# A change to a kernel

A Trainium2 kernel in raw Bass. Each change is traced through the code before it is run; then its result is given, and at the end why.

## The inputs

The reference program's inputs, by name, type and shape:

~~~text
x: float32 [128, 32, 128]
ctx_1024: float32 [128, 257, 128]
mask_BxS2_bk0: bool [128, 257]
mask_Bx1x1xS2_if1: int32 [128, 1, 1, 257]
L0_xattn_g1: float32 [128]
L0_xattn_b1: float32 [128]
L0_xattn_g2: float32 [128]
L0_xattn_b2: float32 [128]
L0_xattn_Wq: float32 [128, 1024]
L0_xattn_Wkv: float32 [128, 2048]
L0_xattn_Wout: float32 [1024, 128]
L0_attn_W_in: float32 [128, 128]
L0_attn_b_in: float32 [128]
L0_attn_W_gate: float32 [128, 128]
L0_attn_b_gate: float32 [128]
L0_attn_forget_lambda: float32 [128]
L0_ffn_w_gate: float32 [384, 128]
L0_ffn_w_up: float32 [384, 128]
L0_ffn_w_down: float32 [128, 384]
L1_xattn_W_q: float32 [128, 128]
L1_xattn_b_q: float32 [128]
L1_xattn_W_k: float32 [128, 128]
L1_xattn_b_k: float32 [128]
L1_xattn_W_v: float32 [128, 128]
L1_xattn_b_v: float32 [128]
L1_xattn_W_o: float32 [128, 128]
L1_xattn_b_o: float32 [128]
L1_attn_W_qkv: float32 [128, 384]
L1_attn_b_qkv: float32 [384]
L1_attn_W_proj: float32 [128, 128]
L1_attn_b_proj: float32 [128]
L1_ffn_gate_w: float32 [16, 128]
L1_ffn_w_gate_up: float32 [16, 128, 128]
L1_ffn_w_down: float32 [16, 64, 128]
L1_ffn_shared_w_gate: float32 [352, 128]
L1_ffn_shared_w_up: float32 [352, 128]
L1_ffn_shared_w_down: float32 [128, 352]
L1_ffn_shared_gate_w: float32 [1, 128]
~~~

## The kernel

This version passes the check below. Parts that the changes do not touch are left out, as marked.

~~~python
from contextlib import ExitStack
import numpy as np
import concourse.bass as bass
from concourse import mybir
F32 = mybir.dt.float32
BF16 = mybir.dt.bfloat16
F32R = mybir.dt.float32r
U8 = mybir.dt.uint8
I32 = mybir.dt.int32
ALU = mybir.AluOpType
ACT = mybir.ActivationFunctionType
AX = mybir.AxisListType
ABSMAX = bass.bass_isa.ReduceOp.absmax
ds = bass.ds
P = 128
B, L, D = 128, 32, 128
N_CTX = 257
TOK = B * L
TILES = TOK // P
BPT = P // L
CH = 512
CHUNKS = TOK // CH
H = 16
DH0 = 64
DH1 = D // H
GROUPS = 4
HG = H // GROUPS
# ... lines 28 to 37 left out
E_N, E_FF = 16, 64
PAIRS = E_N // 2
PARTS = 3
SH_FF = 352
SH_BLOCKS = [(0, 128), (128, 128), (256, 96)]
HI, LO = 0, 1
PASSES = ((LO, HI), (HI, LO), (HI, HI))
even = lambda n: n + n % 2
# ... lines 46 to 106 left out
        z_ready, turned, copied = k.sem(f"{name}_z_ready"), k.sem(f"{name}_turned"), k.sem(f"{name}_copied")
# ... lines 108 to 139 left out
def setup(k, io):
    nc = k.nc
    keep = k.keep
    sb = lambda name, shape, dt=F32: keep.enter_context(nc.sbuf_tensor(name, shape, dt))
    k.x = sb("x", [P, TILES * D])
    k.stats = sb("stats", [P, TILES + 1, 6])
    k.ident = sb("ident", [P, P])
# ... lines 147 to 149 left out
    k.zero = sb("zero", [P, 1])
    k.head_of_feature = sb("head_of_feature", [P, H])
    k.head_in_group4 = sb("head_in_group4", [P, BPT * HG])
    k.group_of_feature = sb("group_of_feature", [GROUPS, P])
# ... lines 154 to 162 left out
    k.wq1, k.wk1, k.wv1, k.wo1 = (sb(n, [P, P]) for n in ("wq1T", "wk1T", "wv1T", "wo1T"))
# ... lines 164 to 168 left out
    ROWS = 12
    k.cols = sb("cols", [P, ROWS])
    (k.b_in, k.b_gate, k.lam, k.bq1, k.bk1, k.bv1, k.bq2, k.bk2, k.bv2, k.g2c, k.b2c, k.shg) = (
        k.cols[:, j:j + 1] for j in range(ROWS))
    k.xattn0_weights = ExitStack()
    k.A, k.U = (k.xattn0_weights.enter_context(nc.sbuf_tensor(n, [P, H, P], F32)) for n in ("A", "U"))
    with ExitStack() as stack:
        tb = lambda name, shape, dt=F32: stack.enter_context(nc.sbuf_tensor(name, shape, dt))
        rows = tb("rows", [ROWS, D])
# ... lines 178 to 193 left out
        turned, copied = k.sem("weights_turned"), k.sem("weights_copied")
        stats_ready = k.sem("x_stats_ready")
        rows_ready, mask_ready, mask_stored = k.sem("shared_gate_row"), k.sem("mask_ready"), k.sem("mask_stored")
        first = [(wkv0[:], io["L0_xattn_Wkv"]), (wq0[:], io["L0_xattn_Wq"]),
                 (wout0[:], io["L0_xattn_Wout"].rearrange("(p r) d -> r p d", r=P))]
# ... lines 199 to 232 left out
        half = lambda t, h: t[DH0 * (h % 2):DH0 * (h % 2 + 1), h // 2, :]
# ... lines 234 to 351 left out
def wait(eng, sem, count):
    if not isinstance(count, int) or count > 0:
        eng.wait_ge(sem, count)
def wait_apart(k, eng, sem, count):
    eng.wait_ge(sem, count)
    eng.sem_inc(k.passed, 1)
# ... lines 358 to 365 left out
def live(g, j, ahead, n=B):
    return not isinstance(g, int) or 0 <= 8 * g + j + ahead < n
# ... lines 368 to 370 left out
    k.tailT = stack.enter_context(nc.sbuf_tensor("tailT", [P, B], F32))
# ... lines 372 to 377 left out
        z2_ready, turned, copied = k.sem("lat_z2_ready"), k.sem("lat_turned"), k.sem("lat_copied")
        scaled, affine_ready, stored = k.sem("lat_scaled"), k.sem("lat_affine_ready"), [k.sem(f"lat_stored{u}") for u in range(2)]
        tail_z, tail_scaled, tail_turned, tail_stored = (k.sem(f"ctx_tail_{n}") for n in ("z", "scaled", "turned", "stored"))
# ... lines 381 to 453 left out
        sb = lambda name, shape, dt=F32: stack.enter_context(nc.sbuf_tensor(name, shape, dt))
        psum = lambda name: stack.enter_context(nc.psum_tensor(name, [P, CH], F32))
        sem = k.sem
        raw = sb("a_raw", [P, 8, 2, D])
# ... lines 458 to 463 left out
        kept = sb("a_kept", [P, 2, BPT, N_CTX], BF16)
        bias = sb("a_bias", [P, 8, KEYS0])
        qT = sb("a_qT", [P, 2, 2, BPT, H, L], F32R)
        neg = sb("a_neg", [P, GROUPS, KEYS0])
        nmax = sb("a_nmax", [P, 2, GROUPS])
        prob = sb("a_prob", [P, 2, GROUPS, KEYS0])
        rsum, rinv = sb("a_rsum", [P, 2, GROUPS]), sb("a_rinv", [P, 2, GROUPS])
        probT = sb("a_probT", [P, 3, CH])
        oT = sb("a_oT", [P, H, P])
        score_ps, turn_ps = [psum("a_score0"), psum("a_score1")], [psum("a_turn0"), psum("a_turn1")]
        out_ps, ctx_ps, q_ps, proj_ps = psum("a_out"), psum("a_ctx"), psum("a_q"), psum("a_proj")
        raw_loaded = [sem(f"a_raw_loaded{j}") for j in range(8)]
        kept_loaded = [sem(f"a_kept_loaded{u}") for u in range(2)]
        tail_loaded = [sem(f"a_tail_loaded{u}") for u in range(2)]
        stats_ready, mv_ready, var_ready, rstd_ready = sem("a_stats_ready"), sem("a_mv_ready"), sem("a_var_ready"), sem("a_rstd_ready")
        z_ready, scaled, xn_ready = sem("a_z_ready"), sem("a_scaled"), sem("a_xn_ready")
        ctx_turned, xnT_hi, xnT_ready, keys_hi, keys_ready = (sem(f"a_{n}") for n in ("ctx_turned", "xnT_hi", "xnT_ready", "tile_keys_hi", "tile_keys_ready"))
        q_ready, q_hi, q_copied = sem("a_q_ready"), sem("a_q_hi"), sem("a_q_copied")
        scored, masked, exped, rinv_ready, prob_ready = (sem(f"a_{n}") for n in ("scored", "masked", "exped", "rinv_ready", "prob_ready"))
        turned, probT_ready = [sem(f"a_turned{n}") for n in range(3)], [sem(f"a_probT_ready{n}") for n in range(3)]
        out_ready, oT_ready, proj_ready, x_added = (sem(f"a_{n}") for n in ("out_ready", "oT_ready", "proj_ready", "x_added"))
        zeroed = sem("a_zeroed")
        x_stats_ready = sem("a_x_stats_ready")
        LEAD, LAG = 5, 1
        TKEYS = (P, P, TAIL0)
        def tile_of(g, j, ahead=0):
            return g * 2 + (j + ahead) // 4
# ... lines 491 to 501 left out
                def load_kept(t, u):
                    sp.dma_start(kept[:, u], k.keep0[ds(t * BPT, BPT), :].unsqueeze(0).broadcast_to([P, BPT, N_CTX]))\
                        .then_inc(kept_loaded[u], 16)
# ... lines 505 to 563 left out
                def mask(g, j, grp):
                    s, n, par = g * 8 + j, (j + 1) % 8, (j + 1) % 2
                    if n % 4 == 0 and grp == 0:
                        dve.wait_ge(keys_ready, tile_of(g, j, 1) + 1)
                    wait_apart(k, dve, scored, s * 4 + (5 + grp))
                    nc.vector.tensor_tensor_reduce(
                        out=neg[:, grp, :], in0=score_ps[grp % 2][:, 0:KEYS0], in1=bias[:, n, :], scale=-DH0 ** -0.5,
                        scalar=3.4e38, op0=ALU.add, op1=ALU.min, accum_out=nmax[:, par, grp:grp + 1]).then_inc(masked, 1)
# ... lines 572 to 631 left out
                def exp(g, j, grp):
                    s, par = g * 8 + j, (j + 1) % 2
                    act.wait_ge(masked, s * 4 + (5 + grp))
                    nc.scalar.activation(prob[:, par, grp, :], neg[:, grp, :], ACT.Exp, bias=nmax[:, par, grp:grp + 1],
                                         scale=-1.0, accum_out=rsum[:, par, grp:grp + 1]).then_inc(exped, 1)
# ... lines 637 to 667 left out
                def score(g, j, grp):
                    s, n, un, bn = g * 8 + j, (j + 1) % 8, (j + 1) // 4 % 2, (j + 1) % 4
                    if grp == 0:
                        pe.wait_ge(xnT_ready, s + 2)
                        if bn == 0:
                            pe.wait_ge(keys_ready, tile_of(g, j, 1) + 1)
                            pe.wait_ge(q_copied, tile_of(g, j, 1) * 4 + 4)
                    wait(pe, masked, s * 4 + (3 + grp))
                    for p, (a, c) in enumerate(PASSES):
                        last = nc.tensor.matmul(score_ps[grp % 2][:, 0:even(KEYS0)], qT[:, a, un, bn, 4 * grp:4 * grp + 4, :],
                                                xnT[:, c, n, :], start=(p == 0), stop=(p == len(PASSES) - 1))
                    last.then_inc(scored, 1)
                def turn(g, j, kt):
                    s, m = g * 8 + j, TKEYS[kt]
                    if kt == 0:
                        pe.wait_ge(prob_ready, s + 1)
                        wait(pe, probT_ready[2], s)
                    if kt == 2:
                        wait_apart(k, pe, probT_ready[0], s + 1)
                    for grp in range(GROUPS):
                        last = nc.tensor.transpose(turn_ps[kt % 2][0:m, grp * P:(grp + 1) * P],
                                                   prob[:, j % 2, grp, kt * P:kt * P + m], k.ident[:])
                    last.then_inc(turned[kt], 1)
                def values(g, j, kt):
                    s, m = g * 8 + j, TKEYS[kt]
                    pe.wait_ge(probT_ready[kt], s + 1)
                    if kt == 0:
                        wait(pe, oT_ready, s)
                    if kt == 2 and j % 4 == 0:
                        pe.wait_ge(tail_loaded[j // 4], (g + 1) * 32)
                    lhsT = xn[:, j, kt, :] if kt < 2 else tail[:, j, :]
                    last = nc.tensor.matmul(out_ps[:], lhsT, probT[0:m, kt, :], start=(kt == 0), stop=(kt == 2))
                    if kt == 2:
                        last.then_inc(out_ready, 1)
# ... lines 702 to 748 left out
        sb = lambda name, shape: stack.enter_context(nc.sbuf_tensor(name, shape, F32))
        psum = lambda name: stack.enter_context(nc.psum_tensor(name, [P, CH], F32))
        sem = k.sem
        yT = sb("r_yT", [P, TOK])
# ... lines 753 to 756 left out
        in_ps, rec_ps = [psum("r_in0"), psum("r_in1")], [psum("r_rec0"), psum("r_rec1")]
# ... lines 758 to 810 left out
        squared, rooted, beta_ready, drive_ready, cleared, scanned, turned, added = (
            sem(f"r_{n}") for n in ("squared", "rooted", "beta_ready", "drive_ready", "cleared", "scanned", "turned", "added"))
# ... lines 813 to 916 left out
def ffn0(k, io):
    nc = k.nc
    with ExitStack() as stack:
        sb = lambda name, shape: stack.enter_context(nc.sbuf_tensor(name, shape, F32))
        sem = k.sem
        yT = sb("f_yT", [P, TOK])
# ... lines 923 to 930 left out
        with ExitStack() as st:
# ... lines 932 to 940 left out
            with nc.Block() as block:
# ... lines 942 to 995 left out
                def _(pool):
                    with pool.Fori(0, CHUNKS) as c:
                        cols = ds(c * CH, CH)
# ... lines 999 to 1113 left out
        down_ps, turn_ps = ([stack.enter_context(nc.psum_tensor(f"f_{n}{u}", [P, CH], F32)) for u in range(2)] for n in ("down", "turn"))
        x_stats_ready, o_scaled, o_quantised, down_done, down_copied, turned, added = (
            sem(f"f_{n}") for n in ("x_stats_ready", "o_scaled", "o_quantised", "down_done", "down_copied", "turned", "added"))
        with nc.Block() as block:
            @block.scalar
            def _(act):
                def scale_o(c):
                    o = up[:, :, ds(c * CH, CH)]
                    nc.scalar.activation(o, o, ACT.Identity, bias=k.rne[:], scale=o_inv).then_inc(o_scaled, 1)
                def two_chunks(c, more):
                    for u in range(2):
# ... lines 1125 to 1128 left out
                        nc.scalar.activation(part[:, u, 0:CH], down_ps[u][:], ACT.Copy).then_inc(down_copied, 1)
# ... lines 1130 to 1137 left out
            def _(dve):
# ... lines 1139 to 1142 left out
                def two_chunks(c, more):
                    for u in range(2):
# ... lines 1145 to 1148 left out
                        nc.vector.tensor_tensor(xc, turn_ps[u][:], xc, ALU.add).then_inc(added, 1)
# ... lines 1150 to 1161 left out
            def _(pe):
# ... lines 1163 to 1167 left out
                                                start=(j == 0), stop=(j == FB0 - 1))
                    last.then_inc(down_done, 1)
                with pe.Fori(0, CHUNKS // 2) as g:
                    c = g * 2
                    down(c, 0)
                    down(c, 1)
                    for u in range(2):
                        pe.wait_ge(down_copied, c + (u + 2))
                        pe.wait_ge(added, c + 1)
                        for j in range(4):
                            last = nc.tensor.transpose(turn_ps[u][:, j * P:(j + 1) * P], part[:, u, j * P:(j + 1) * P], k.ident[:])
                        last.then_inc(turned, 1)
def xattn1(k, io):
    nc = k.nc
# ... lines 1182 to 1188 stand in the diff
            layer_norm_T(k, "b_ln", yT)
# ... lines 1190 to 1197 stand in the diff
                def _(sp):
                    sp.dma_start(tail[:], io["ctx_1024"][:, N_CTX - 1, :]).then_inc(tail_loaded, 16)
                    sp.wait_ge(v_copied, 1)
                    sp.dma_start(k.v_tail_dram, v_tail[:]).then_inc(v_stored, 16)
                    sp.wait_ge(v_stored, 16)
                @block.tensor
                def _(pe):
                    def queries(c):
                        for u in range(2):
                            pe.wait_ge(copied, c + (u + 1))
                            nc.tensor.matmul(q_ps[u][:], k.wq1[:], yT[:, ds((c + u) * CH, CH)], start=True, stop=True)\
                                .then_inc(projected, 1)
                    queries(0)
                    queries(2)
                    pe.wait_ge(tail_loaded, 16)
                    nc.tensor.transpose(tail_ps[:], tail[:], k.ident[:]).then_inc(tail_turned, 1)
                    pe.wait_ge(tail_ready, 1)
                    nc.tensor.matmul(v_ps[:], tailT[:], k.wv1[:], start=True, stop=True).then_inc(v_done, 1)
                    with pe.Fori(2, CHUNKS // 2) as g:
                        queries(g * 2)
                @block.scalar
                def _(act):
                    act.sem_inc(copied, 2)
                    with act.Fori(0, CHUNKS // 2) as g:
# ... lines 1222 to 1231 stand in the diff
                    dve.wait_ge(tail_turned, 1)
# ... lines 1233 to 1513 stand in the diff
        step(t // 4, t % 4)
    with eng.Fori(1, TILES // 4 - 2) as g:
        for u in range(4):
            step(g, u)
    for t in range(TILES - 8, TILES + lag):
        step(t // 4, t % 4)
def live_tile(g, u, ahead):
    return not isinstance(g, int) or 0 <= 4 * g + u + ahead < TILES
def attn1(k, io):
    nc = k.nc
    sem = k.sem
    POOL_HEADS = 12
    with ExitStack() as stack:
        sb = lambda name, shape, dt=F32: stack.enter_context(nc.sbuf_tensor(name, shape, dt))
        psum = lambda name: stack.enter_context(nc.psum_tensor(name, [P, CH], F32))
        mean, rstd = ln_stats(k, stack, "s_ln")
        z, y = sb("s_z", [P, 2, D]), sb("s_y", [P, 4, BPT, HG, L])
        q, keys = sb("s_q", [P, 2, P]), sb("s_keys", [P, 2, P])
        spread = sb("s_spread", [P, 2, BPT, H, L])
        v = sb("s_v", [P, 4, BPT, D])
        shifted, expd = sb("s_shifted", [P, 2, H, L]), sb("s_expd", [P, 2, H, L])
        rmax, rsum, rinv = sb("s_rmax", [P, H]), sb("s_rsum", [P, H]), sb("s_rinv", [P, 2, H])
        probT, out, oT = sb("s_probT", [P, GROUPS, P]), sb("s_out", [P, 2, D]), sb("s_oT", [P, P])
        query_row, mask_row = sb("s_query_row", [L, P], BF16), sb("s_mask_row", [L, H, L], BF16)
        y_ps, qk_ps, v_ps, turn_ps, out_ps, proj_ps = (psum(f"s_{n}_ps") for n in ("y", "qk", "v", "turn", "out", "proj"))
        score_ps = [psum("s_score0"), psum("s_score1")]
        rows_ready, z_ready, y_turned, y_ready, qk_done, q_ready, keys_ready, spread_pool, spread_act, v_done, v_ready, biased = (
            sem(f"s_{n}") for n in ("rows_ready", "z_ready", "y_turned", "y_ready", "qk_done", "q_ready", "keys_ready", "spread_pool",
                                    "spread_act", "v_done", "v_ready", "biased"))
        scored, max_ready, shift_ready, exped, sum_ready, rinv_ready, turned, probT_ready = (
            sem(f"s_{n}") for n in ("scored", "max_ready", "shift_ready", "exped", "sum_ready", "rinv_ready", "turned", "probT_ready"))
        out_done, out_ready, out_turned, oT_ready, proj_done, x_added = (
            sem(f"s_{n}") for n in ("out_done", "out_ready", "out_turned", "oT_ready", "proj_done", "x_added"))
        x_stats_ready = sem("s_x_stats_ready")
        LEAD, LAG = 5, 2
        row_wide = lambda a, n: a.unsqueeze(2).broadcast_to([P, H, n])
        with nc.Block() as block:
            @block.gpsimd
            def _(pool):
                def step(g, u):
                    t = g * 4 + u
                    if live_tile(g, u, 2):
                        n = u % 2
                        wait(pool, keys_ready, t + 3)
                        wait(pool, scored, t + 1)
                        nc.gpsimd.tensor_tensor(
                            spread[:, n, :, 0:POOL_HEADS, :],
                            keys[:, n].rearrange("p (b l) -> p b l", l=L).unsqueeze(2).broadcast_to([P, BPT, POOL_HEADS, L]),
                            k.head_of_feature[:, 0:POOL_HEADS].unsqueeze(1).unsqueeze(3).broadcast_to([P, BPT, POOL_HEADS, L]),
# ... lines 1563 to 1567 left out
                run_tiles(pool, step, LEAD, LAG)
# ... lines 1569 to 1615 left out
            def _(act):
                def step(g, u):
# ... lines 1618 to 1622 left out
                    if live_tile(g, u, 2):
# ... lines 1624 to 1626 left out
                        for h in range(POOL_HEADS, H):
                            last = nc.scalar.activation(spread[:, n, :, h, :], keys[:, n].rearrange("p (b l) -> p b l", l=L), ACT.Copy,
                                                        scale=k.head_of_feature[:, h:h + 1])
# ... lines 1630 to 1650 left out
            def _(pe):
                def step(g, u):
# ... lines 1653 to 1657 left out
                    if live_tile(g, u, 1):
# ... lines 1659 to 1663 left out
                        nc.tensor.matmul(score_ps[n][:], query_row[:], mask_row[:].rearrange("p h l -> p (h l)"), start=True, stop=False,
                                         skip_group_check=True)
                        for b in range(BPT):
                            rows = slice(b * L, (b + 1) * L)
# ... lines 1668 to 1694 left out
                    if live_tile(g, u, 0):
# ... lines 1696 to 1698 left out
                        for grp in range(GROUPS):
                            for b in range(BPT):
                                rows = slice(b * L, (b + 1) * L)
                                cols = slice(grp * HG * DH1, (grp + 1) * HG * DH1)
                                last = nc.tensor.matmul(out_ps[rows, cols], probT[:, grp, rows], v[:, u, b, cols], start=True, stop=True,
                                                        skip_group_check=True)
# ... lines 1705 to 1709 left out
        last = nc.tensor.matmul(out, w(a), x(b), start=(start and n == 0), stop=(stop and n == len(PASSES) - 1))
    return last
def moe_routing(k, yT, y, combT, share, sh_row, weights, loads):
    nc = k.nc
    sem = k.sem
    GRP = CH // P
    with ExitStack() as stack:
        sb = lambda name, shape, dt=F32: stack.enter_context(nc.sbuf_tensor(name, shape, dt))
        psum = lambda name: stack.enter_context(nc.psum_tensor(name, [P, CH], F32))
        logitT = sb("mr_logitT", [E_N, 2, CH])
        logits, rest, marked, first, second = (sb(f"mr_{n}", [P, TILES, E_N]) for n in ("logits", "rest", "marked", "first", "second"))
# ... lines 1721 to 1726 left out
        routed, copied, turned, gathered, y_hi, y_lo, loaded, w_hi, w_lo = (
            sem(f"mr_{n}") for n in ("routed", "copied", "turned", "gathered", "y_hi", "y_lo", "loaded", "w_hi", "w_lo"))
# ... lines 1729 to 1737 left out
                def turn(c, u):
                    pe.wait_ge(gathered, c + (u + 1))
                    wait_apart(k, pe, copied, c + (u + 3))
                    for j in range(GRP):
                        last = nc.tensor.transpose(token_ps[u][:, j * E_N:(j + 1) * E_N], logitT[:, u, j * P:(j + 1) * P],
                                                   k.ident[0:E_N, 0:E_N])
                    last.then_inc(turned, 1)
# ... lines 1745 to 1886 left out
    sem = k.sem
# ... lines 1888 to 1890 left out
        sb = lambda name, shape: stack.enter_context(nc.sbuf_tensor(name, shape, F32))
        yT = sb("m_yT", [P, TOK])
# ... lines 1893 to 1911 left out
        psum = lambda name: stack.enter_context(nc.psum_tensor(name, [P, CH], F32))
        act_in, mul_in = ([psum(f"m_{n}{u}") for u in range(2)] for n in ("g", "h"))
        wide_ps, expert_ps, shared_ps, turn_ps = (psum(f"m_{n}") for n in ("wide", "expert", "shared", "turn"))
# ... lines 1915 to 1920 left out
        experts_copied, shared_taken, total_ready, turned, x_added = (
            sem(f"m_{n}") for n in ("experts_copied", "shared_taken", "total_ready", "turned", "x_added"))
# ... lines 1923 to 2068 left out
    def sem(name):
        k.in_use.append(nc.alloc_semaphore(name=name))
        return k.in_use[-1]
# ... lines 2072 to 2121 left out
def kernel(**inputs):
# ... lines 2123 to 2128 left out
    for name, a in {**inputs, **constants()}.items():
# ... lines 2130 to 2133 left out
        io[name] = nc.dram_tensor(f"in_{name}", a.shape, _mybir.dt.from_np(a.dtype), kind="ExternalInput").ap()
# ... lines 2135 to 2138 left out
~~~

## The check

Each version is built for the chip and then run in the instruction-level simulator with its race detector on. The run must end, and the outputs must be finite and agree with the reference within bounds. A version can fail by a data race, a semaphore race, a deadlock, NaN or inf, wrong values, a read of memory that it has not written, or a refusal by the build. The simulator fills memory that was never written with NaN and refuses most reads of bytes that still belong to an earlier tile. The race detector takes semaphore waits and drains, with what follows from them, as order. Queue order serves between TensorE's matmuls and transposes, except in the row-tile case below; on another engine it does not order a compute instruction's write after an earlier compute instruction's read, whatever the distance. It also counts as data races, when nothing orders them, two engines on one PSUM bank and 32-partition quadrant, reads included; two matmuls from different row tiles of one tiling mode into one bank and quadrant; and two Pool instructions in which different Q7 cores both read or both write the same 16 partitions, the cores being counted from each operand's start partition. A wait on an engine's compute instruction covers its earlier compute instructions. Most reads of SBUF or PSUM bytes last written under another tensor's name are refused, padding included.

## Change 1, to the kernel above

~~~diff
--- before.py
+++ after.py
@@ -1182,7 +1182,7 @@
     sem = k.sem
     with ExitStack() as stack:
         sb = lambda name, shape, dt=F32: stack.enter_context(nc.sbuf_tensor(name, shape, dt))
-        q_all = sb("b_q", [P, 2, TOK], F32R)
+        q_all = sb("b_q", [P, TOK])
         tailT = sb("b_tailT", [P, B])
         with ExitStack() as st:
             yT = st.enter_context(nc.sbuf_tensor("b_yT", [P, TOK], F32))
@@ -1190,8 +1190,8 @@
             tail, v_tail = (st.enter_context(nc.sbuf_tensor(n, [B, D], F32)) for n in ("b_tail", "b_v_tail"))
             q_ps = [st.enter_context(nc.psum_tensor(f"b_q_ps{u}", [P, CH], F32)) for u in range(2)]
             tail_ps, v_ps = (st.enter_context(nc.psum_tensor(n, [P, P], F32)) for n in ("b_tail_ps", "b_v_tail_ps"))
-            projected, copied, split, tail_loaded, tail_turned, tail_ready, v_done, v_copied, v_stored = (
-                sem(f"b_pre_{n}") for n in ("projected", "copied", "split", "tail_loaded", "tail_turned", "tail_ready", "v_done",
+            projected, copied, tail_loaded, tail_turned, tail_ready, v_done, v_copied, v_stored = (
+                sem(f"b_pre_{n}") for n in ("projected", "copied", "tail_loaded", "tail_turned", "tail_ready", "v_done",
                                             "v_copied", "v_stored"))
             with nc.Block() as block:
                 @block.sync
@@ -1222,10 +1222,7 @@
                         c = g * 2
                         for u in range(2):
                             act.wait_ge(projected, c + (u + 1))
-                            cols = ds((c + u) * CH, CH)
-                            for target in (q_all[:, HI, cols], yT[:, cols]):
-                                last = nc.scalar.activation(target, q_ps[u][:], ACT.Identity, bias=k.bq1)
-                            last.then_inc(copied, 1)
+                            nc.scalar.activation(q_all[:, ds((c + u) * CH, CH)], q_ps[u][:], ACT.Identity, bias=k.bq1).then_inc(copied, 1)
                     act.wait_ge(copied, CHUNKS + 2)
                 @block.vector
                 def _(dve):
@@ -1233,281 +1230,263 @@
                     nc.vector.tensor_copy(tailT[:], tail_ps[:]).then_inc(tail_ready, 1)
                     dve.wait_ge(v_done, 1)
                     nc.vector.tensor_copy(v_tail[:], v_ps[:]).then_inc(v_copied, 1)
-                    for c in range(0, CHUNKS, 2):
-                        cols = slice(c * CH, (c + 2) * CH)
-                        dve.wait_ge(copied, c + 4)
-                        nc.vector.tensor_tensor(q_all[:, LO, cols], yT[:, cols], q_all[:, HI, cols], ALU.subtract).then_inc(split, 1)
-                    dve.wait_ge(split, CHUNKS // 2)
         raw = sb("b_raw", [P, 8, 2, D])
-        ctxT = sb("b_ctxT", [P, 8, N_CTX])
+        W0, C0 = 0, P
+        turned_in = sb("b_turned_in", [P, 8, P + N_CTX])
         kept = sb("b_kept", [P, 2, BPT, N_CTX], BF16)
         bias = sb("b_bias", [P, 8, N_CTX])
-        v_row = sb("b_v_row", [GROUPS, 2, BPT, D])
-        v_last = sb("b_v_last", [GROUPS, 8, D])
-        qbd = sb("b_qbd", [P, 2, 4, H, L], F32R)
-        k_whole = sb("b_k_whole", [P, 2, N_CTX])
-        kT = sb("b_kT", [P, 2, 4, even(N_CTX)], F32R)
-        v = sb("b_v", [P, 4, 2, D])
-        neg = sb("b_neg", [P, GROUPS, N_CTX])
+        v_rows = sb("b_v_rows", [P, 2, BPT, D])
+        qbd = sb("b_qbd", [P, 2, BPT, HG, L])
+        kT = sb("b_kT", [P, 4, N_CTX])
+        v = sb("b_v", [P, 8, 2, D])
+        neg = sb("b_neg", [P, 2, GROUPS, N_CTX])
         nmax = sb("b_nmax", [P, 2, GROUPS])
-        prob = sb("b_prob", [P, 2, GROUPS, N_CTX])
-        rsum, rinv = sb("b_rsum", [P, 2, GROUPS]), sb("b_rinv", [P, 2, GROUPS])
-        probT, lastT = sb("b_probT", [P, 2, CH]), sb("b_lastT", [GROUPS, P])
+        prob = sb("b_prob", [P, 4, GROUPS, N_CTX])
+        rsum, rinv = sb("b_rsum", [P, 4, GROUPS]), sb("b_rinv", [P, 4, GROUPS])
+        probT = sb("b_probT", [P, 2, CH])
+        last_part = sb("b_last_part", [P, 2, D])
         weight = sb("b_weight", [P, 2, D])
-        weightT = sb("b_weightT", [P, P])
         own = sb("b_own", [P, BPT, HG, L])
         oT_sum, oT = sb("b_oT_sum", [P, P]), sb("b_oT", [P, P])
         psum = lambda name: stack.enter_context(nc.psum_tensor(name, [P, CH], F32))
-        score_ps, turn_ps = [psum("b_score0"), psum("b_score1")], [psum("b_turn0"), psum("b_turn1")]
-        out_ps, ctx_ps, k_ps, v_ps = psum("b_out"), psum("b_ctx"), psum("b_k"), psum("b_v_ps")
-        weight_ps, last_ps, proj_ps = ctx_ps[:, 2 * P:3 * P], ctx_ps[0:GROUPS, 3 * P:4 * P], out_ps[:, P:2 * P]
+        score_ps = [psum(f"b_score{g}") for g in range(GROUPS)]
+        turn_ps = [psum("b_turn0"), psum("b_turn1")]
+        out_ps, in_ps = psum("b_out"), psum("b_in")
+        proj_ps = out_ps[:, P:2 * P]
         raw_loaded = [sem(f"b_raw_loaded{j}") for j in range(8)]
-        kept_loaded, v_row_loaded = ([sem(f"b_{n}_loaded{u}") for u in range(2)] for n in ("kept", "v_row"))
-        ctx_turned, ctxT_ready, keys_ready, q_ready = sem("b_ctx_turned"), sem("b_ctxT_ready"), sem("b_tile_keys_ready"), sem("b_q_ready")
-        k_done, k_taken, k_hi, k_ready, v_done, v_ready = (sem(f"b_{n}") for n in ("k_done", "k_taken", "k_hi", "k_ready", "v_done", "v_ready"))
+        kept_loaded, v_rows_loaded = ([sem(f"b_{n}_loaded{u}") for u in range(2)] for n in ("kept", "v_rows"))
+        in_turned, in_copied, keys_ready, q_ready = sem("b_in_turned"), sem("b_in_copied"), sem("b_tile_keys_ready"), sem("b_q_ready")
+        k_done, k_ready, v_done, v_ready = (sem(f"b_{n}") for n in ("k_done", "k_ready", "v_done", "v_ready"))
         scored, masked, exped, rinv_ready = (sem(f"b_{n}") for n in ("scored", "masked", "exped", "rinv_ready"))
-        turned, probT_ready = [sem(f"b_turned{n}") for n in range(3)], [sem(f"b_probT_ready{n}") for n in range(3)]
-        out_ready, weight_ready, weight_turned, weightT_ready, own_ready, sum_ready, oT_ready, proj_ready, x_added = (
-            sem(f"b_{n}") for n in ("out_ready", "weight_ready", "weight_turned", "weightT_ready", "own_ready", "sum_ready", "oT_ready",
+        turned, probT_ready = [sem(f"b_turned{n}") for n in range(2)], [sem(f"b_probT_ready{n}") for n in range(2)]
+        out_ready, weight_ready, last_ready, own_ready, sum_ready, oT_ready, proj_ready, x_added = (
+            sem(f"b_{n}") for n in ("out_ready", "weight_ready", "last_ready", "own_ready", "sum_ready", "oT_ready",
                                     "proj_ready", "x_added"))
         x_stats_ready, biased = sem("b_x_stats_ready"), sem("b_biased")
-        LEAD, LAG = 5, 1
+        LEAD, LAG = 5, 2
         def tile_of(g, j, ahead=0):
             return g * 2 + (j + ahead) // 4
+        def upto(g, s, n):
+            return min(s + n, B) if isinstance(g, int) else s + n
         with nc.Block() as block:
             @block.sync
             def _(sp):
                 def load_raw(g, j):
                     sp.dma_start(raw[:, j % 8], io["ctx_1024"][ds(g * 8 + j, 1), 0:2 * P, :].rearrange(
                         "b (t p) d -> p (b t) d", p=P)).then_inc(raw_loaded[j % 8], 16)
-                def load_rows(t, u):
-                    batches = ds(t * BPT, BPT)
-                    sp.dma_start(kept[:, u], k.keep1[batches, :].unsqueeze(0).broadcast_to([P, BPT, N_CTX])).then_inc(kept_loaded[u], 16)
-                    sp.dma_start(v_row[:, u], k.v_tail_dram[batches, :].unsqueeze(0).broadcast_to([GROUPS, BPT, D]))\
-                        .then_inc(v_row_loaded[u], 16)
+                def load_kept(t, u):
+                    sp.dma_start(kept[:, u], k.keep1[ds(t * BPT, BPT), :].unsqueeze(0).broadcast_to([P, BPT, N_CTX]))\
+                        .then_inc(kept_loaded[u], 16)
+                def load_v_rows(t, u):
+                    sp.dma_start(v_rows[:, u], k.v_tail_dram[ds(t * BPT, BPT), :].unsqueeze(0).broadcast_to([P, BPT, D]))\
+                        .then_inc(v_rows_loaded[u], 16)
                 def step(g, j):
                     s, t, u, b = g * 8 + j, tile_of(g, j), j // 4, j % 4
                     if live(g, j, 8):
-                        wait(sp, ctx_turned, s + 1)
+                        wait(sp, in_turned, s + 1)
                         load_raw(g + 1, j)
                     if b == 1 and live(g, j, 8):
-                        wait(sp, k_taken, s + 3)
+                        wait(sp, k_ready, (t + 1) * BPT)
                         wait(sp, keys_ready, t + 1)
-                        load_rows(t + 2, u)
-                load_rows(0, 0)
+                        load_kept(t + 2, u)
+                    if b == 3 and live(g, j, 8):
+                        wait(sp, last_ready, (t + 1) * BPT)
+                        load_v_rows(t + 2, u)
+                load_kept(0, 0)
                 for j in range(3):
                     load_raw(0, j)
+                load_v_rows(0, 0)
                 run_steps(sp, step, LEAD)
             @block.gpsimd
             def _(pool):
                 def step(g, j):
                     s, t, u, b = g * 8 + j, tile_of(g, j), j // 4, j % 4
+                    if b == 0 and live(g, j, 4):
+                        wait(pool, scored, t * BPT)
+                        nc.gpsimd.tensor_tensor(
+                            qbd[:, 1 - u], q_all[:, ds((t + 1) * P, P)].rearrange("p (b l) -> p b l", l=L).unsqueeze(2).broadcast_to([P, BPT, HG, L]),
+                            k.head_in_group4[:].rearrange("p (b h) -> p b h", h=HG).unsqueeze(3).broadcast_to([P, BPT, HG, L]),
+                            ALU.mult).then_inc(q_ready, 1)
                     if b == 2 and live(g, j, 0):
                         xt = k.x[:, ds(t * D, D)]
                         nc.gpsimd.tensor_tensor(xt, xt, k.bo[:], ALU.add).then_inc(biased, 1)
-                    if live(g, j, 3):
-                        wait(pool, scored, s * 4)
-                        for half in (HI, LO):
-                            last = nc.gpsimd.tensor_tensor(
-                                qbd[:, half, (j + 3) % 4], q_all[:, half, ds((s + 3) * L, L)].unsqueeze(1).broadcast_to([P, H, L]),
-                                k.head_of_feature[:].unsqueeze(2).broadcast_to([P, H, L]), ALU.mult)
-                        last.then_inc(q_ready, 1)
-                    if live(g, j, 3):
-                        n = (j + 3) % 4
-                        pool.wait_ge(k_hi, s + 4)
-                        nc.gpsimd.tensor_tensor(kT[:, LO, n, 0:N_CTX], k_whole[:, n % 2, :], kT[:, HI, n, 0:N_CTX], ALU.subtract).then_inc(k_ready, 1)
                     if live(g, j, 1):
-                        par = (j + 1) % 2
+                        n, par = (j + 1) % 4, (j + 1) % 2
+                        if n == 0:
+                            pool.wait_ge(v_rows_loaded[(j + 1) // 4 % 2], (g + (j + 1) // 8 + 1) * 16)
+                        pool.wait_ge(exped, s * 4 + 8)
+                        wait(pool, out_ready, s)
+                        nc.gpsimd.tensor_tensor(last_part[:, par].rearrange("p (g f) -> p g f", g=GROUPS),
+                                                v_rows[:, (j + 1) // 4 % 2, n].rearrange("p (g f) -> p g f", g=GROUPS),
+                                                prob[:, n, :, N_CTX - 1:N_CTX].broadcast_to([P, GROUPS, L]), ALU.mult).then_inc(last_ready, 1)
                         pool.wait_ge(rinv_ready, s + 2)
-                        wait(pool, weight_turned, s)
                         nc.gpsimd.tensor_tensor(weight[:, par].rearrange("p (g f) -> p g f", g=GROUPS),
                                                 k.own_value[:].rearrange("p (g f) -> p g f", g=GROUPS),
-                                                rinv[:, par, :].unsqueeze(2).broadcast_to([P, GROUPS, L]), ALU.mult).then_inc(weight_ready, 1)
+                                                rinv[:, n, :].unsqueeze(2).broadcast_to([P, GROUPS, L]), ALU.mult).then_inc(weight_ready, 1)
                     if b == 3 and live(g, j, 8):
                         slots = slice(4 * u, 4 * u + 4)
-                        wait(pool, out_ready, s + 1)
-                        nc.gpsimd.tensor_copy(ctxT[:, slots, N_CTX - 1:N_CTX], tailT[:, ds((t + 2) * BPT, BPT)].unsqueeze(2))
-                        pool.wait_ge(v_row_loaded[u], (g + 2) * 16)
-                        nc.gpsimd.tensor_tensor(v_last[:, slots, :], v_row[:, u],
-                                                k.group_of_feature[:].unsqueeze(1).broadcast_to([GROUPS, BPT, D]), ALU.mult)
+                        wait(pool, k_done, (t + 1) * BPT)
+                        wait(pool, v_done, (t + 1) * BPT)
+                        nc.gpsimd.tensor_copy(turned_in[:, slots, C0 + N_CTX - 1:C0 + N_CTX], tailT[:, ds((t + 2) * BPT, BPT)].unsqueeze(2))
+                        wait(pool, masked, (t + 1) * BPT * GROUPS)
                         wait_apart(k, pool, kept_loaded[u], (g + 2) * 16)
                         nc.gpsimd.tensor_scalar(bias[:, slots, :], kept[:, u], NEG1, -NEG1, ALU.mult, ALU.add).then_inc(keys_ready, 1)
-                for half in (HI, LO):
-                    nc.gpsimd.tensor_copy(kT[:, half, :, N_CTX:], k.zero[:].unsqueeze(1).broadcast_to([P, 4, even(N_CTX) - N_CTX]))
                 run_steps(pool, step, LEAD)
             @block.vector
             def _(dve):
                 def mask(g, j, grp):
-                    s, n, par = g * 8 + j, (j + 1) % 8, (j + 1) % 2
-                    if n % 4 == 0 and grp == 0:
-                        dve.wait_ge(keys_ready, tile_of(g, j, 1) + 1)
-                    wait_apart(k, dve, scored, s * 4 + (5 + grp))
+                    s, n, par = g * 8 + j, (j + 2) % 8, j % 2
+                    if grp == 0:
+                        if n % 4 == 0:
+                            dve.wait_ge(keys_ready, tile_of(g, j, 2) + 1)
+                        wait_apart(k, dve, scored, s + 3)
                     nc.vector.tensor_tensor_reduce(
-                        out=neg[:, grp, :], in0=score_ps[grp % 2][:, 0:N_CTX], in1=bias[:, n, :], scale=-DH1 ** -0.5,
+                        out=neg[:, par, grp, :], in0=score_ps[grp][:, 0:N_CTX], in1=bias[:, n, :], scale=-DH1 ** -0.5,
                         scalar=3.4e38, op0=ALU.add, op1=ALU.min, accum_out=nmax[:, par, grp:grp + 1]).then_inc(masked, 1)
                 def step(g, j):
                     s, t, u, b = g * 8 + j, tile_of(g, j), j // 4, j % 4
-                    if live(g, j, 1):
-                        mask(g, j, 0)
-                        mask(g, j, 1)
+                    if live(g, j, 2):
+                        for grp in range(3):
+                            mask(g, j, grp)
                     if live(g, j, 0):
                         dve.wait_ge(turned[0], s + 1)
                         nc.vector.tensor_copy(probT[:, 0, :], turn_ps[0][:]).then_inc(probT_ready[0], 1)
+                    if live(g, j, 2):
+                        mask(g, j, 3)
                     if live(g, j, 1):
-                        mask(g, j, 2)
-                        mask(g, j, 3)
-                    if live(g, j, 3):
-                        dve.wait_ge(k_done, s + 4)
-                        dve.wait_ge(kept_loaded[(j + 3) // 4 % 2], (g + (j + 3) // 8 + 1) * 16)
-                        wait(dve, k_ready, s + 2)
-                        nc.vector.scalar_tensor_tensor(k_whole[:, (j + 3) % 2, :], k_ps[:, 0:N_CTX], k.bk1,
-                                                       kept[:, (j + 3) // 4 % 2, (j + 3) % 4, :], ALU.add, ALU.mult).then_inc(k_taken, 1)
+                        n = (j + 1) % 4
+                        dve.wait_ge(exped, s * 4 + 8)
+                        wait(dve, weight_ready, s - 2)
+                        nc.vector.reciprocal(rinv[:, n, :], rsum[:, n, :]).then_inc(rinv_ready, 1)
                     if live(g, j, 0):
                         dve.wait_ge(out_ready, s + 1)
-                        dve.wait_ge(weightT_ready, s + 1)
-                        nc.vector.tensor_tensor(own[:, b].rearrange("p h l -> p (h l)"), out_ps[:, 0:P], weightT[:], ALU.mult)\
-                            .then_inc(own_ready, 1)
-                    if live(g, j, 1):
-                        par = (j + 1) % 2
-                        dve.wait_ge(exped, s * 4 + 8)
-                        wait(dve, weight_ready, s)
-                        nc.vector.reciprocal(rinv[:, par, :], rsum[:, par, :]).then_inc(rinv_ready, 1)
-                    if live(g, j, 4):
-                        dve.wait_ge(ctx_turned, s + 5)
-                        nc.vector.tensor_copy(ctxT[:, (j + 4) % 8, 0:2 * P], ctx_ps[:, 0:2 * P]).then_inc(ctxT_ready, 1)
-                    if b == 0 and live(g, j, -1):
+                        dve.wait_ge(in_copied, s + 5)
+                        nc.vector.tensor_tensor(own[:, b].rearrange("p h l -> p (h l)"), out_ps[:, 0:P], turned_in[:, (j + 4) % 8, W0:W0 + P],
+                                                ALU.mult).then_inc(own_ready, 1)
+                    if b == 1 and live(g, j, -4):
                         dve.wait_ge(biased, t)
                         dve.wait_ge(proj_ready, t)
                         xt = k.x[:, ds((t - 1) * D, D)]
                         nc.vector.tensor_tensor(xt, proj_ps, xt, ALU.add).then_inc(x_added, 1)
+                    if live(g, j, 4):
+                        n = (j + 4) % 4
+                        dve.wait_ge(k_done, s + 5)
+                        dve.wait_ge(kept_loaded[(j + 4) // 4 % 2], (g + (j + 4) // 8 + 1) * 16)
+                        nc.vector.scalar_tensor_tensor(kT[:, n, :], turn_ps[0][:, 0:N_CTX], k.bk1, kept[:, (j + 4) // 4 % 2, n, :],
+                                                       ALU.add, ALU.mult).then_inc(k_ready, 1)
+                    if b == 1 and live(g, j, -4):
                         wait_apart(k, dve, x_added, t)
                         tile_stats(k, t - 1).then_inc(x_stats_ready, 1)
                     if b == 3 and live(g, j, 0):
                         dve.wait_ge(own_ready, s + 1)
+                        wait(dve, oT_ready, t)
                         nc.vector.tensor_reduce(oT_sum[:], own[:].rearrange("p b h l -> p b l h"), AX.X, ALU.add).then_inc(sum_ready, 1)
                 run_steps(dve, step, LEAD, LAG)
                 dve.wait_ge(x_stats_ready, TILES)
             @block.scalar
             def _(act):
                 def exp(g, j, grp):
-                    s, par = g * 8 + j, (j + 1) % 2
-                    act.wait_ge(masked, s * 4 + (5 + grp))
-                    nc.scalar.activation(prob[:, par, grp, :], neg[:, grp, :], ACT.Exp, bias=nmax[:, par, grp:grp + 1],
-                                         scale=-1.0, accum_out=rsum[:, par, grp:grp + 1]).then_inc(exped, 1)
+                    s, n, par = g * 8 + j, (j + 2) % 4, j % 2
+                    act.wait_ge(masked, s * 4 + (9 + grp))
+                    nc.scalar.activation(prob[:, n, grp, :], neg[:, par, grp, :], ACT.Exp, bias=nmax[:, par, grp:grp + 1],
+                                         scale=-1.0, accum_out=rsum[:, n, grp:grp + 1]).then_inc(exped, 1)
                 def step(g, j):
                     s, t, u, b = g * 8 + j, tile_of(g, j), j // 4, j % 4
-                    if live(g, j, 1):
+                    if live(g, j, 2):
+                        wait(act, last_ready, s - 1)
+                        wait(act, rinv_ready, s - 1)
                         exp(g, j, 0)
-                        exp(g, j, 1)
-                    if b == 0 and live(g, j, -1):
-                        act.wait_ge(sum_ready, t)
-                        nc.scalar.activation(oT[:], oT_sum[:], ACT.Identity, bias=k.bv1).then_inc(oT_ready, 1)
                     if live(g, j, 0):
                         act.wait_ge(turned[1], s + 1)
                         nc.scalar.activation(probT[:, 1, :], turn_ps[1][:], ACT.Copy).then_inc(probT_ready[1], 1)
-                        act.wait_ge(weight_turned, s + 1)
-                        wait(act, own_ready, s)
-                        nc.scalar.activation(weightT[:], weight_ps, ACT.Copy).then_inc(weightT_ready, 1)
-                        nc.scalar.activation(lastT[:], last_ps, ACT.Copy).then_inc(probT_ready[2], 1)
-                    if live(g, j, 1):
-                        exp(g, j, 2)
-                        exp(g, j, 3)
-                    if live(g, j, 3):
-                        act.wait_ge(v_done, s + 4)
-                        nc.scalar.activation(v[:, (j + 3) % 4], v_ps[:, 0:2 * P].rearrange("p (t d) -> p t d", d=D), ACT.Copy)\
+                    if live(g, j, 4) or live(g, j, 0):
+                        first = W0 if live(g, j, 0) else C0
+                        end = C0 + 2 * P if live(g, j, 4) else C0
+                        act.wait_ge(in_turned, s + 5)
+                        nc.scalar.activation(turned_in[:, (j + 4) % 8, first:end], in_ps[:, first:end], ACT.Copy).then_inc(in_copied, 1)
+                    if live(g, j, 2):
+                        for grp in range(1, GROUPS):
+                            exp(g, j, grp)
+                    if b == 0 and live(g, j, -1):
+                        act.wait_ge(sum_ready, t)
+                        wait(act, proj_ready, t - 1)
+                        nc.scalar.activation(oT[:], oT_sum[:], ACT.Identity, bias=k.bv1).then_inc(oT_ready, 1)
+                    if live(g, j, 4):
+                        act.wait_ge(v_done, s + 5)
+                        nc.scalar.activation(v[:, (j + 4) % 8], turn_ps[1][:, 0:2 * P].rearrange("p (t d) -> p t d", d=D), ACT.Copy)\
                             .then_inc(v_ready, 1)
-                        n = (j + 3) % 4
-                        act.wait_ge(k_taken, s + 4)
-                        nc.scalar.activation(kT[:, HI, n, 0:N_CTX], k_whole[:, n % 2, :], ACT.Copy).then_inc(k_hi, 1)
                 run_steps(act, step, LEAD, LAG)
             @block.tensor
             def _(pe):
-                def score(g, j, grp):
-                    s, n = g * 8 + j, (j + 1) % 4
-                    if grp == 0:
-                        pe.wait_ge(k_ready, s + 2)
-                        pe.wait_ge(q_ready, s + 2)
-                    wait(pe, masked, s * 4 + (3 + grp))
-                    for p, (a, c) in enumerate(PASSES):
-                        last = nc.tensor.matmul(score_ps[grp % 2][:, 0:even(N_CTX)], qbd[:, a, n, 4 * grp:4 * grp + 4, :], kT[:, c, n, :],
-                                                start=(p == 0), stop=(p == len(PASSES) - 1))
+                def score(g, j):
+                    s, n, tile = g * 8 + j, (j + 2) % 4, (j + 2) // 4 % 2
+                    pe.wait_ge(k_ready, s + 3)
+                    if n == 0:
+                        pe.wait_ge(q_ready, tile_of(g, j, 2) + 1)
+                    wait(pe, masked, s * 4 + 8)
+                    for grp in range(GROUPS):
+                        rows = slice(grp * 32, grp * 32 + 32)
+                        last = nc.tensor.matmul(score_ps[grp][:, 0:N_CTX], qbd[rows, tile, n], kT[rows, n, :], start=True, stop=True)
                     last.then_inc(scored, 1)
                 def turn(g, j, kt):
-                    s = g * 8 + j
-                    if kt == 0:
-                        pe.wait_ge(exped, s * 4 + 4)
-                    if kt < 2:
-                        for grp in range(GROUPS):
-                            last = nc.tensor.transpose(turn_ps[kt][:, grp * P:(grp + 1) * P],
-                                                       prob[:, j % 2, grp, kt * P:(kt + 1) * P], k.ident[:])
-                    else:
-                        last = nc.tensor.transpose(last_ps, prob[:, j % 2, :, N_CTX - 1], k.ident[:])
+                    for grp in range(GROUPS):
+                        last = nc.tensor.transpose(turn_ps[kt][:, grp * P:(grp + 1) * P],
+                                                   prob[:, j % 4, grp, kt * P:(kt + 1) * P], k.ident[:])
                     last.then_inc(turned[kt], 1)
                 def values(g, j, kt):
-                    s, b = g * 8 + j, j % 4
+                    s = g * 8 + j
                     pe.wait_ge(probT_ready[kt], s + 1)
-                    if kt == 0:
-                        pe.wait_ge(v_ready, s + 1)
-                        wait(pe, own_ready, s)
-                        if b == 1 and live(g, j, -4):
-                            pe.wait_ge(x_added, tile_of(g, j))
-                    if kt < 2:
-                        for grp in range(GROUPS):
-                            rows = slice(grp * 32, grp * 32 + 32)
-                            nc.tensor.matmul(out_ps[rows, 0:P], v[:, j % 4, kt, rows], probT[:, kt, grp * P:(grp + 1) * P],
-                                             start=(kt == 0), stop=False, skip_group_check=True)
-                    else:
-                        nc.tensor.matmul(out_ps[:, 0:P], v_last[:, j, :], lastT[:], start=False, stop=True,
-                                         skip_group_check=True).then_inc(out_ready, 1)
+                    for grp in range(GROUPS):
+                        rows = slice(grp * 32, grp * 32 + 32)
+                        last = nc.tensor.matmul(out_ps[rows, 0:P], v[:, j, kt, rows], probT[:, kt, grp * P:(grp + 1) * P],
+                                                start=False, stop=(kt == 1), skip_group_check=True)
+                    return last
                 def step(g, j):
                     s, t, u, b = g * 8 + j, tile_of(g, j), j // 4, j % 4
-                    here, ahead = live(g, j, 0), live(g, j, 1)
+                    here, ahead = live(g, j, 0), live(g, j, 4)
+                    if live(g, j, 2):
+                        score(g, j)
+                    if here:
+                        pe.wait_ge(exped, s * 4 + 4)
+                        pe.wait_ge(k_ready, upto(g, s, 4))
+                        turn(g, j, 0)
+                        pe.wait_ge(v_ready, upto(g, s, 4))
+                        turn(g, j, 1)
+                    if here or ahead:
+                        wait(pe, in_copied, s + 4)
+                        if here:
+                            pe.wait_ge(weight_ready, s + 1)
+                            last = nc.tensor.transpose(in_ps[:, W0:W0 + P], weight[:, j % 2], k.ident[:])
+                        if ahead:
+                            n = (j + 4) % 8
+                            pe.wait_ge(raw_loaded[n], (g + (j + 4) // 8 + 1) * 16)
+                            for kt in range(2):
+                                last = nc.tensor.transpose(in_ps[:, C0 + kt * P:C0 + (kt + 1) * P], raw[:, n, kt, :], k.ident[:])
+                        last.then_inc(in_turned, 1)
+                    if here:
+                        wait(pe, own_ready, s)
+                    if b == 1 and live(g, j, -4):
+                        pe.wait_ge(oT_ready, t)
+                        nc.tensor.matmul(proj_ps, oT[:], k.wo1[:], start=True, stop=True, skip_group_check=True).then_inc(proj_ready, 1)
+                    if here:
+                        if b == 2 and live(g, j, -4):
+                            pe.wait_ge(x_added, t)
+                        pe.wait_ge(last_ready, s + 1)
+                        nc.tensor.matmul(out_ps[:, 0:P], last_part[:, j % 2], k.ident[:], start=True, stop=False, skip_group_check=True)
+                        values(g, j, 0)
+                        values(g, j, 1).then_inc(out_ready, 1)
                     if ahead:
-                        score(g, j, 0)
-                        score(g, j, 1)
-                    if here:
-                        turn(g, j, 0)
-                        turn(g, j, 1)
-                    if here:
-                        pe.wait_ge(ctxT_ready, s + 4 if live(g, j, 3) else B)
-                        turn(g, j, 2)
-                        pe.wait_ge(weight_ready, s + 1)
-                        nc.tensor.transpose(weight_ps, weight[:, j % 2], k.ident[:]).then_inc(weight_turned, 1)
-                    if ahead:
-                        score(g, j, 2)
-                        score(g, j, 3)
-                    if live(g, j, 3):
-                        n = (j + 3) % 8
-                        pe.wait_ge(ctxT_ready, s + 4)
+                        n = (j + 4) % 8
+                        pe.wait_ge(in_copied, s + 5)
                         if n % 4 == 0:
-                            pe.wait_ge(keys_ready, tile_of(g, j, 3) + 1)
-                        wait(pe, k_taken, s + 3)
-                        nc.tensor.matmul(k_ps[:, 0:N_CTX], k.wk1[:], ctxT[:, n, :], start=True, stop=True).then_inc(k_done, 1)
-                    if here:
-                        values(g, j, 0)
-                    if live(g, j, 3):
-                        n = (j + 3) % 8
-                        wait(pe, v_ready, s + 3)
+                            pe.wait_ge(keys_ready, tile_of(g, j, 4) + 1)
+                        wait(pe, k_ready, s + 4)
+                        nc.tensor.matmul(turn_ps[0][:, 0:N_CTX], k.wk1[:], turned_in[:, n, C0:C0 + N_CTX], start=True, stop=True).then_inc(k_done, 1)
+                        wait(pe, v_ready, s + 4)
                         for kt in range(2):
-                            last = nc.tensor.matmul(v_ps[:, kt * D:(kt + 1) * D], ctxT[:, n, kt * P:(kt + 1) * P], k.wv1[:],
+                            last = nc.tensor.matmul(turn_ps[1][:, kt * D:(kt + 1) * D], turned_in[:, n, C0 + kt * P:C0 + (kt + 1) * P], k.wv1[:],
                                                     start=True, stop=True)
                         last.then_inc(v_done, 1)
-                    if here:
-                        values(g, j, 1)
-                    if b == 0 and live(g, j, -1):
-                        pe.wait_ge(oT_ready, t)
-                        nc.tensor.matmul(proj_ps, oT[:], k.wo1[:], start=not here, stop=True, skip_group_check=True).then_inc(proj_ready, 1)
-                    if here:
-                        values(g, j, 2)
-                    if live(g, j, 4):
-                        n = (j + 4) % 8
-                        pe.wait_ge(raw_loaded[n], (g + (j + 4) // 8 + 1) * 16)
-                        wait(pe, ctxT_ready, s + 4)
-                        if here:
-                            pe.wait_ge(weightT_ready, s + 1)
-                        for kt in range(2):
-                            last = nc.tensor.transpose(ctx_ps[:, kt * P:(kt + 1) * P], raw[:, n, kt, :], k.ident[:])
-                        last.then_inc(ctx_turned, 1)
                 run_steps(pe, step, LEAD, LAG)
 def run_tiles(eng, step, lead, lag):
     for t in range(-lead, 4):
~~~

### Trace

1. The hunks, in order.
 - `q_all` goes from `[P, 2, TOK]` F32R to `[P, TOK]` F32. The semaphore `split` is dropped.
 - ACT now makes one activation per half-chunk into `q_all`. The DVE subtract loop and its wait go.
 - Buffers: `turned_in` (8 slots of weightT + ctxT), `v_rows` on all partitions, `qbd` in 2 tile slots, `kT` in 4 slots, `v` in 8, `neg` in 2, `prob`/`rsum`/`rinv` in 4, `last_part`.
 - PSUM: four `score_ps`, two `turn_ps`, `out_ps`, `in_ps`.
 - Semaphores: `in_turned`, `in_copied`, `last_ready`, `v_rows_loaded` and others are renamed or added. `LAG` becomes 2.
 - SP: `load_rows` is split into `load_kept` (b == 1) and `load_v_rows` (b == 3), each with one call before `run_steps`.
 - Pool: `qbd` per tile, `last_part`, `weight`, tail column, bias.
 - DVE, ACT and PE: scores two steps ahead, keys and values four ahead, projection at b == 1.

2. Prologue. Does anything still wait on `split`? Its only waits are removed with it. ACT increments `copied` on each activation and keeps `act.wait_ge(copied, CHUNKS + 2)`. PE's `queries` wait on that same count, so the `q_ps` handover is unchanged. `yT` is now only read there.

3. PSUM space: 4 + 2 + 1 + 1 = 8 banks. `in_ps` uses 384 of 512 columns, and `out_ps` uses 256. It fits.

4. Score row tiles. Four K=32 matmuls start at partitions 0, 32, 64 and 96, and the PSUM page warns against different row tiles in one bank. Here `score_ps[grp]` gives each its own bank. Before them stands `wait(pe, masked, s * 4 + 8)`, which means items up to s+1 are fully masked. The width 257 is odd, but the operands are plain F32 now. No conflict.

5. `qbd` slots. At s=-4 (g=-1, j=4), Pool writes slot 0 with tile 0. At s=0 it writes slot 1 with tile 1. At s=4 slot 0 takes tile 2 after `scored` ≥ 4, so items 0 to 3 are done. `score` at n == 0 waits `q_ready` at tile + 1. Ordered.

6. `turn_ps` sharing. At step s, `turn(g, j, 0)` overwrites keys of item s+3, and it waits `k_ready` at `upto(g, s, 4)`. The key matmul of item s+4 comes after `values`, which waited `probT_ready[0]` ≥ s+1. `turn_ps[1]` follows the same pattern with `v_ready`. At s=125 `upto` gives 128, which is reachable. These close.

7. `out_ps` holds both item sums and `proj_ps`. At s=4t+1, PE issues the projection and then the item's three parts. DVE reads the projection only after `dve.wait_ge(out_ready, s + 1)` for `own`, so PE has finished with the bank. The next PE write, at b == 2, waits `x_added` ≥ t. At s=129 no item is live; `oT_ready` 32 follows own 128. The start on `last_part` clears bits for the bank, but the projection is already a finished sum.

8. Ring slots.
 - `prob`: item s+2 replaces item s-2, and ACT waits `last_ready` ≥ s-1. The step before had waited `turned[1]` ≥ s.
 - `rsum`: `rinv_ready` ≥ s-1.
 - `neg`: DVE at step s-1 waited `exped` ≥ 4s+4, so item s is read.
 - `weight` and `last_part`: Pool waits `out_ready` ≥ s.
 
 All four hold.

9. First writes. `turned_in` column C0+256 for slots 0 to 3 has to be written before the key matmul at s=-4. Pool does this at s=-5: g=-1, j=3, b=3, and `live(g, j, 8)` sees 3. The `k_done`, `v_done` and `masked` waits have non-positive counts there and vanish. So the lead really includes s=-5. `load_raw` confirms it: `for j in range(3)` loads raw 0 to 2 and s=-5 loads `load_raw(0, 3)`. The body of `run_steps` is left out. `run_tiles` prints `for t in range(-lead, 4)`, and both facts fit only a start at -5.

10. Does SP then load the `v_rows` slots once each? Before the loop stands `load_v_rows(0, 0)`: slot 0, rows 0 to 3, +16 on `v_rows_loaded[0]`. At s=-5, t = tile_of(-1, 3) = -2, u = 0, b = 3, and `live(g, j, 8)` is true. Then `wait(sp, last_ready, (t + 1) * BPT)` has count -4 and emits nothing, and `load_v_rows(t + 2, u)` is `load_v_rows(0, 0)` again. The prologue call suits a b == 1 load, as `load_kept` has: its first loop load is s=-3, tile 1. A b == 3 load already covers tile 0.

11. Is there an order between the two? SP issues the first, then in step -5 `load_raw(0, 3)`, whose `in_turned` count is -4, and then the second. No wait lies between. The DMA page of the Trainium skill states that two DMAs on one queue are not ordered, and that only the completion semaphore orders them. Both write all of `v_rows[:, 0]`. That is an unordered write after write in SBUF.

12. Consequences on the semaphore. `v_rows_loaded[0]` now counts 32 for tile 0. Pool at s=-1 waits for (−1 + 1 + 1) · 16 = 16, which mixed increments of the two DMAs can meet. The second copy may also still be writing while `last_part` reads the slot. At s=7 (g=0, j=7) the wait for tile 2 is 32, already met by the duplicates, so Pool may read tile 0's rows before the s=3 load lands. Wrong values would follow as well, if the run got there.

13. Do other loads double? `load_kept(0, 0)` is followed by tile 1 at s=-3, and at s=1 by tile 2 with waits `k_ready` ≥ 4 and `keys_ready` ≥ 1. Slot 1 of `v_rows` starts at s=-1 with tile 1. Only slot 0 of `v_rows` is doubled.

14. Weighing. The duplicate DMA is present on every schedule and is met at the very start of this block: the two data writes overlap before any Pool wait on the semaphore. The semaphore fault of step 12 is certain too, but it shows at the increments or the wait, after the data. Stale `v_rows` at item 8 comes later still. The forecast is a failure reported first as a data race on `b_v_rows`, with a semaphore race on `v_rows_loaded[0]` as the near alternative.

Verdict before the run: it fails with a data race (chance of passing: 7 in 100).

### Result

The version failed with a data race.

~~~text
RaceCondition: Single-core race (core 0)
WRITE(b_v_rows) without proper synchronization with prior op WRITE(b_v_rows) that updates b_v_rows_loaded0 to 16, but this WRITE only waited on b_v_rows_loaded0 >= 0 since its last clear or decrement (28 increments before that are not counted). Both are SDMA packets (numbered per (queue, engine) ring, over the whole run, in the order their producers registered them): prior is packets on HWDGE queue of SP (qSPDynamicHW) engines 0,1,2,3,4,5,6,7,8,9,10,11,12,13,14,15 (#275 on engine 0); current is packets on HWDGE queue of SP (qSPDynamicHW) engines 0,1,2,3,4,5,6,7,8,9,10,11,12,13,14,15 (#277 on e [cut]
Prior Instruction I-7445 :  SP DMACopy out=[dt.float32@b_v_rows_set:[[1024, 128], [1, 512]]] in=[dt.float32@ctx_tail_values_set:[[0, 128], [1, 512]]] queue=qSPDynamicHW mode=Copy oob_is_err=True cce_op=AluOpType.bypass single_packet=False ant_dge_precooked=True  update:S[b_v_rows_loaded0]+=16
Current Instruction I-7447 :  SP DMACopy out=[dt.float32@b_v_rows_set:[[1024, 128], [1, 512]]] in=[dt.float32@ctx_tail_values_set:[[0, 128], [1, 512]]] queue=qSPDynamicHW mode=Copy oob_is_err=True cce_op=AluOpType.bypass single_packet=False ant_dge_precooked=True  update:S[b_v_rows_loaded0]+=16
~~~

## Trying a fix

Steps 10 and 11 found this fault: I-7445 is the `load_v_rows(0, 0)` call before `run_steps`, and I-7447 the same load issued by the loop. Packets #275 and #277 fill one slot, with no wait between. The added prologue call is the surplus one.

~~~diff
--- before.py
+++ after.py
@@ -1296,5 +1296,4 @@
                 for j in range(3):
                     load_raw(0, j)
-                load_v_rows(0, 0)
                 run_steps(sp, step, LEAD)
             @block.gpsimd
~~~

The loop then loads tile 0 at s=-5, tile 1 at s=-1 and tile 2 at s=3 after `last_ready` reaches 4. Pool's counts of 16 at s=-1 and 32 at s=7 name exactly those loads of slot 0. No wait loses its source and no space changes. The remaining risk is a second fault in the rewritten pipeline that the early race hid; the printed slot reuses and PSUM handovers recount as ordered. Chance of passing: 88 in 100.

The patched version passed the check.

The pass confirms that the surplus load was the only fault the check could meet, and that step 13 was right that no other load doubles; the patched version was not run on a chip. The patch cures the fault: tile 0 is now loaded by the loop alone, at s=-5. It adds no wait and gives up no part of the pipeline, only the added prologue line. No other printed place needs mending.

## Why change 1 failed

The rule is the Trainium skill's DMA page: sharing a queue does not order a DMA's read or write after an earlier DMA's write; a wait for the full completion count does. Within one ring a later write does come after an earlier read, but here both accesses are writes. Before the change, one `load_rows(0, 0)` stood ahead of the loop and `load_rows` ran at b == 1, so the first load in the loop was tile 1's, at s=-3, into the other slot.

The two writes carry the same bytes, so the overlap alone would leave correct data. A chip can still be harmed through the count, as step 12 works out; the DMA page describes that hazard for two DMAs in flight on one semaphore.

The trace in hindsight. Steps 10 and 11 decided it; step 9's start at s=-5 rested on the left-out `run_steps`, inferred from `load_raw`, and the result agrees. Step 1 is false in "one activation per half-chunk": each activation covers `ds((c + u) * CH, CH)`, one whole chunk of 512 columns. Recounted, step 12's figures hold: 16 at s=-1, 32 at s=7, and 32 already reachable by the duplicates. That second fault is absent from the patched version, where tile 0 adds 16 and tile 2 the next 16. The pass also settles, for the checker, the bank-sharing, ring-slot and tail-column doubts of steps 4 to 9.

To carry over. When a software-pipelined load moves to another phase of the step, run the first lead step by hand and check whether the loop already makes the load that the prologue makes. Count the increments per slot against the first waits.
